# A change to a kernel

A Trainium2 kernel in Tile for eight cores. Each change is traced through the code before it is run; then its result is given, and at the end why.

## The inputs

From the reference program:

~~~python
kernel_name = 'mk_flamingo_gated_d1_seqx_r4_19befd'
~~~

The reference program's inputs, by name, type and shape, before any split over the cores:

~~~text
x: bfloat16 [8, 112, 256]
ctx_768: bfloat16 [8, 375, 192]
g_xattn: bfloat16 [1]
g_ffn: bfloat16 [1]
L0_xattn_Wq: bfloat16 [256, 256]
L0_xattn_bq: bfloat16 [256]
L0_xattn_Wk: bfloat16 [192, 256]
L0_xattn_bk: bfloat16 [256]
L0_xattn_Wv: bfloat16 [192, 256]
L0_xattn_bv: bfloat16 [256]
L0_xattn_Wo: bfloat16 [256, 256]
L0_xattn_bo: bfloat16 [256]
L0_ffn_wg: bfloat16 [256, 8]
L0_ffn_W: bfloat16 [8, 256, 256]
L0_ffn_b: bfloat16 [8, 256]
~~~

## The kernel

This version passes the check below.

~~~python
from concourse import mybir, bass
from concourse.libnrt import PhysicalAddress, get_dma_mask_from_physical, logical_to_physical_core_id
F32 = mybir.dt.float32
BF = mybir.dt.bfloat16
I32 = mybir.dt.int32
A = mybir.AluOpType
ACT = mybir.ActivationFunctionType
X = mybir.AxisListType.X
CORES = ("core_a", "core_b", "hbm")
NT, NK, D, DC, H, HD, E = 112, 375, 256, 192, 16, 16, 8
KP = 125
SAFE_SCORE = 64.0
RUNS = ((0, 56), (56, 112))
NODE = 128
def route_to_rank0(arm):
    rank = arm.logical % 8
    node = arm.node_id_4 & 1
    dst = logical_to_physical_core_id(arm.logical - rank, node, trn_type="TRN2")
    mask = get_dma_mask_from_physical(arm.pa.phys, dst)
    return rank, PhysicalAddress.from_phys(dst), mask
def route_mask(arm, r):
    src = logical_to_physical_core_id(arm.logical + r, arm.node_id_4 & 1, trn_type="TRN2")
    return get_dma_mask_from_physical(src, arm.pa.phys)
def input_shard_spec():
    return {
        "x": (CORES, None, None),
        "ctx_768": (CORES, None, None),
        "L0_ffn_W": (CORES, None, None),
    }
def kernel(tc, ins, outs):
    nc = tc.nc
    groups = [list(range(8))]
    out = outs[0]
    V, S, G, T = nc.vector, nc.scalar, nc.gpsimd, nc.tensor
    ET = mybir.EngineType
    with tc.sbuf_pool(name="sb", bufs=1) as sb, tc.psum_pool(name="ps", bufs=1) as ps, \
            tc.manual_schedule():
        def t(shape, dt, name):
            return sb.tile(shape, dt, name=name)
        def misc(shape, dt, name):
            return ps.tile(shape, dt, name=name, tag="misc", bufs=2)
        def bank(shape, dt, name):
            return ps.tile(shape, dt, name=name, tag="aps", bufs=2)
        ctx_sb = t([KP, 3, DC], BF, "ctx_sb")
        x_ext = t([NT + 1, D], BF, "x_ext")
        wk_sb = t([97, 2, D], BF, "wk_sb")
        wv_sb = t([97, 2, D], BF, "wv_sb")
        wq_sb = t([128, 2, D], BF, "wq_sb")
        bq_sb = t([128, D], BF, "bq_sb")
        wo_sb = t([128, 2, D], BF, "wo_sb")
        w_own = t([128, 2, D], BF, "w_own")
        wt_own = t([128, 2, D], BF, "wt_own")
        wt_all = t([128, E, 2, D], BF, "wt_all")
        wg_sb = t([128, 2, E], BF, "wg_sb")
        b_sb = t([128, D], BF, "b_sb")
        g_bf = t([128, 2], BF, "g_bf")
        warm = t([128, 128], BF, "warm")
        ones = t([128, 128], BF, "ones")
        V.memset(warm[:], 0.0)
        V.memset(ones[:], 1.0)
        V.memset(bq_sb[:], 0.0)
        nc.sync.dma_start(out=x_ext[0:NT, :], in_=ins["x"][0])
        nc.sync.dma_start(out=ctx_sb[:], in_=ins["ctx_768"][0].rearrange("(p c) d -> p c d", c=3))
        nc.sync.dma_start(out=wk_sb[0:96, :, :], in_=ins["L0_xattn_Wk"].rearrange("(c p) n -> p c n", c=2))
        nc.sync.dma_start(out=wq_sb[:], in_=ins["L0_xattn_Wq"].rearrange("(c p) n -> p c n", c=2))
        nc.sync.dma_start(out=bq_sb[0:1, :], in_=ins["L0_xattn_bq"][:].unsqueeze(0))
        nc.sync.dma_start(out=x_ext[NT:NT + 1, :], in_=ins["L0_xattn_bo"][:].unsqueeze(0))
        nc.sync.dma_start(out=wk_sb[96:97, 1, :], in_=ins["L0_xattn_bk"][:].unsqueeze(0))
        nc.sync.dma_start(out=wv_sb[0:96, :, :], in_=ins["L0_xattn_Wv"].rearrange("(c p) n -> p c n", c=2))
        nc.sync.dma_start(out=wv_sb[96:97, 1, :], in_=ins["L0_xattn_bv"][:].unsqueeze(0))
        nc.sync.dma_start(out=w_own[:], in_=ins["L0_ffn_W"][0].rearrange("(c p) h -> p c h", c=2))
        nc.sync.dma_start(out=g_bf[:, 0:1], in_=ins["g_xattn"][:].unsqueeze(0).broadcast_to([128, 1]))
        nc.sync.dma_start(out=g_bf[:, 1:2], in_=ins["g_ffn"][:].unsqueeze(0).broadcast_to([128, 1]))
        wo_v = ins["L0_xattn_Wo"].rearrange("(g k r i) n -> r g i k n", g=2, k=2, r=2)
        for j in range(4):
            nc.sync.dma_start(out=wo_sb[32 * j:32 * j + 32, :, :], in_=wo_v[j // 2, j % 2])
        nc.sync.dma_start(out=wg_sb[:], in_=ins["L0_ffn_wg"].rearrange("(c p) e -> p c e", c=2))
        ident = t([128, 128], BF, "ident")
        quarter = t([128, 8], BF, "quarter")
        hm = t([128, 8], BF, "hm")
        par = t([128, 2], F32, "par")
        v_aug = t([KP, 3, H + 3, 17], BF, "v_aug")
        ctxT = t([97, 2, NK], BF, "ctxT")
        qblk = t([128, 2, 8, NT], BF, "qblk")
        eps = t([NT + 1, 1], F32, "eps")
        inv_d = t([128, 1], BF, "inv_d")
        ind2 = t([128, 1], F32, "ind2")
        identx = t([NT + 1, NT], BF, "identx")
        iota8 = t([NT, E], mybir.dt.uint32, "iota8")
        steps = t([NT, 15], BF, "steps")
        before = t([NT, 9], BF, "before")
        tri = t([NT, 128], BF, "tri")
        S.add_instruction(mybir.InstLoadActFuncSet(name=nc.get_next_instruction_name(), act_func_set_id=6))
        V.memset(quarter[:], 0.25)
        V.memset(identx[:], 1.0)
        V.memset(eps[:], 1e-5)
        V.memset(inv_d[:], -1.0 / D)
        V.memset(ctxT[96:97, 1, :], 1.0)
        V.memset(v_aug[:, :, :, 16:17], 1.0)
        ohT = t([128, NT], BF, "ohT")
        ohs = t([NT, 128], BF, "ohs")
        V.memset(ohs[:], 0.0)
        V.memset(b_sb[:], 0.0)
        nc.sync.dma_start(out=b_sb[0:E, :], in_=ins["L0_ffn_b"][:])
        x1cT = t([128, 2, 128], BF, "x1cT")
        V.memset(x1cT[:, :, NT:128], 0.0)
        V.memset(steps[:, 0:7], 1.0)
        V.memset(before[:, 8:9], 1.0)
        V.memset(steps[:, 7:15], 0.0)
        G.affine_select(out=ident[:], in_=ones[:], pattern=[[-1, 128]], compare_op=A.is_equal,
                        fill=0.0, base=0, channel_multiplier=1)
        G.affine_select(out=hm[:], in_=quarter[:], pattern=[[-16, 8]], compare_op=A.is_ge,
                        fill=0.0, base=0, channel_multiplier=1)
        G.affine_select(out=hm[:], in_=hm[:], pattern=[[16, 8]], compare_op=A.is_ge,
                        fill=0.0, base=15, channel_multiplier=-1)
        G.affine_select(out=identx[0:NT, :], in_=ones[0:NT, 0:NT], pattern=[[-1, NT]], compare_op=A.is_equal,
                        fill=0.0, base=0, channel_multiplier=1)
        G.memset(qblk[:], 0.0)
        G.tensor_scalar(out=ind2[:], in0=ident[:, NT:NT + 1], scalar1=-2.0, scalar2=None, op0=A.mult)
        G.iota(iota8[:], [[1, E]], base=0, channel_multiplier=0)
        G.affine_select(out=tri[:], in_=ones[0:NT, :], pattern=[[1, 128]], compare_op=A.is_gt,
                        fill=0.0, base=0, channel_multiplier=-1)
        pid = G.partition_id()
        fin_all = t([NT, 8, D], BF, "fin_all")
        G.memset(fin_all[:], 0.0)
        expT = t([KP, 12, 464], BF, "expT")
        G.memset(expT[:, :, 448:464], 0.0)
        G.tensor_copy(out=before[:, 0:8], in_=steps[:, bass.ds(7 - pid, 8)])
        wps = ps.tile([128, 128], F32, name="wps", tag="st", bufs=4)
        for n in [32] * 16 + [64] * 12 + [128] * 12:
            T.matmul(wps[:, 0:n], warm[:], warm[:, 0:n], start=True, stop=True)
        kT = t([128, 2, NK], BF, "kT")
        qT = t([128, 2, NT], BF, "qT")
        attn = t([NT, D], BF, "attn")
        attnT = t([128, 2, NT], BF, "attnT")
        rec = t([NT, H], F32, "rec")
        xn = t([NT, D], BF, "xn")
        xc = t([NT + 1, D], BF, "xc")
        xt = t([NT + 1, D], BF, "xt")
        xnT = t([128, 2, NT], BF, "xnT")
        nm1 = t([NT + 1, 1], F32, "nm1")
        bo_scr = t([NT + 1, D], BF, "bo_scr")
        km = t([128, 2], F32, "km")
        qm = t([128, 2], F32, "qm")
        kq = t([128, 2], BF, "kq")
        mm = t([1, 1], F32, "mm")
        safe = t([1, 1], I32, "safe")
        st1 = t([NT + 1, 6], F32, "st1")
        mv1 = t([NT + 1, 2], F32, "mv1")
        rs1 = t([NT, 1], F32, "rs1")
        V.bn_stats(out=st1[0:NT, :], in_=x_ext[0:NT, :])
        V.bn_aggr(out=mv1[0:NT, :], in_=st1[0:NT, :])
        S.activation(out=rs1[:], in_=mv1[0:NT, 1:2], func=ACT.Ln, bias=eps[0:NT, :])
        S.activation(out=rs1[:], in_=rs1[:], func=ACT.Exp, scale=-0.5)
        V.tensor_reduce(out=par[:], in_=hm[:].rearrange("p (r a) -> p a r", a=2), axis=X, op=A.add)
        V.memset(v_aug[:, :, H:H + 3, 0:16], 0.0)
        cps = []
        for hc in range(2):
            cp = misc([96, 3, 128], BF, "cps")
            cps.append(cp)
            for c in range(3):
                T.transpose(cp[:, c, 0:KP], ctx_sb[:, c, 96 * hc:96 * hc + 96], ident[0:KP, 0:KP])
        S.copy(out=ctxT[0:96, 0, :].rearrange("p (c k) -> p c k", c=3), in_=cps[0][:, :, 0:KP])
        V.tensor_scalar(out=xn[:], in0=x_ext[0:NT, :], scalar1=mv1[0:NT, 0:1], scalar2=rs1[:], op0=A.subtract,
                        op1=A.mult)
        S.activation(out=bo_scr[96:NT + 1, :], in_=x_ext[96:NT + 1, :], func=ACT.Copy, scale=1.0 / D,
                     accum_out=mv1[96:NT + 1, 0:1])
        V.tensor_copy(out=ctxT[0:96, 1, :].rearrange("p (c k) -> p c k", c=3), in_=cps[1][:, :, 0:KP])
        xps = ps.tile([128, 2, 128], BF, name="xps", tag="st", bufs=4)
        qps = [ps.tile([128, NT], F32, name="qps", tag="st", bufs=4) for _ in range(2)]
        for g in range(2):
            T.matmul(qps[g][:], bq_sb[:, 128 * g:128 * g + 128], ones[:, 0:NT], start=True, stop=False)
        for c in range(2):
            T.transpose(xps[:, c, 0:NT], xn[:, 128 * c:128 * c + 128], ident[0:NT, 0:NT])
        V.tensor_copy(out=xnT[:], in_=xps[:, :, 0:NT])
        kps = []
        def kproj(g, c):
            cs = slice(128 * g, 128 * g + 128)
            if c == 0:
                kps.append(misc([128, NK], F32, "kps"))
                T.matmul(kps[g][:], wk_sb[0:96, 0, cs], ctxT[0:96, 0, :], start=True, stop=False)
            else:
                T.matmul(kps[g][:], wk_sb[0:97, 1, cs], ctxT[0:97, 1, :], start=False, stop=True)
        def qproj(g):
            cs = slice(128 * g, 128 * g + 128)
            T.matmul(qps[g][:], wq_sb[:, 0, cs], xnT[:, 0, :], start=False, stop=False)
            T.matmul(qps[g][:], wq_sb[:, 1, cs], xnT[:, 1, :], start=False, stop=True)
        vpss, wpss = {}, {}
        def vproj_mm(c):
            vps = bank([KP, D], F32, "vps") if c < 2 else misc([KP, D], F32, "vps")
            ks = slice(KP * c, KP * c + KP)
            T.matmul(vps[:], ctxT[0:96, 0, ks], wv_sb[0:96, 0, :], start=True, stop=False)
            T.matmul(vps[:], ctxT[0:97, 1, ks], wv_sb[0:97, 1, :], start=False, stop=True)
            vpss[c] = vps
        def vproj_out(c):
            vps = vpss[c]
            V.tensor_copy(out=v_aug[:, c, 0:H, 0:16], in_=vps[:].rearrange("p (h d) -> p h d", h=H))
        def qmask(eng, r):
            p = slice(32 * r, 32 * r + 32)
            if eng is G:
                for g in range(2):
                    G.tensor_tensor(out=qblk[p, g, 2 * r:2 * r + 2, :],
                                    in0=qT[p, g, :].unsqueeze(1).broadcast_to([32, 2, NT]),
                                    in1=par[p, :].unsqueeze(2).broadcast_to([32, 2, NT]), op=A.mult)
                return
            for a in range(2):
                eng.tensor_scalar(out=qblk[p, 0:2, 2 * r + a, :], in0=qT[p, 0:2, :], scalar1=par[p, a:a + 1],
                                  scalar2=None, op0=A.mult)
        sts = {}
        def scores(i):
            r = i // 3
            sts[i] = ps.tile([KP, 512], F32, name="st", tag="st", bufs=4)
            for n in range(2):
                g, c = divmod(2 * (i % 3) + n, 3)
                T.matmul(sts[i][:, 224 * n:224 * n + 224], kT[:, g, KP * c:KP * c + KP],
                         qblk[:, g, 2 * r:2 * r + 2, :], start=True, stop=True)
        def exps(i):
            S.activation(out=expT[:, i, 0:448], in_=sts[i][:, 0:448], func=ACT.Exp)
        def pv(ap, i, cols=64):
            r = i // 3
            first, last = (0, 5) if r < 2 else (3 * r, 3 * r + 2)
            for n in range(2):
                g, c = divmod(2 * (i % 3) + n, 3)
                for a in range(2):
                    o = 224 * n + a * NT
                    h = 8 * g + 2 * r + a
                    T.matmul(ap[:, (4 * r if r < 2 else 0) + 2 * g + a, 0:cols], expT[:, i, o:o + 128],
                             v_aug[:, c, h:h + 4, :].rearrange("p h d -> p (h d)")[:, 0:cols],
                             start=(i == first and n == 0 and a == 0), stop=(i == last and n == 1 and a == 1))
        def inverse(ap, j, m):
            V.reciprocal(out=rec[:, j:j + m], in_=ap[0:NT, :, 16])
        def scale(ap, j, m):
            V.tensor_tensor(out=attn[:, 16 * j:16 * (j + m)].rearrange("p (j d) -> p j d", j=m), in0=ap[0:NT, :, 0:16],
                            in1=rec[:, j:j + m].unsqueeze(2).broadcast_to([NT, m, 16]), op=A.mult)
        def attn_transpose(k, tag, eng=None):
            tp = ps.tile([128, NT], BF, name="tp", tag=tag, bufs=4 if tag == "st" else 2)
            T.transpose(tp[:], attn[:, 128 * k:128 * k + 128], ident[0:NT, 0:NT])
            if eng is S:
                S.copy(out=attnT[:, k, :], in_=tp[:])
            else:
                V.tensor_copy(out=attnT[:, k, :], in_=tp[:])
        def own_weights_t(hc):
            wpss[hc] = misc([128, 2, 128], BF, "wps")
            for c in range(2):
                T.transpose(wpss[hc][:, c, :], w_own[:, c, 128 * hc:128 * hc + 128], ident[:])
        def own_weights_out(hc):
            V.tensor_copy(out=wt_own[:, hc, :].rearrange("p (c f) -> p c f", c=2), in_=wpss[hc][:])
        tg = t([128, 2], F32, "tg")
        sc_x = t([128, 1], F32, "sc_x")
        wo_t = t([128, 2, D], BF, "wo_t")
        wo_c = t([128, 2, D], BF, "wo_c")
        wom = t([128, 2], F32, "wom")
        tgx, tgf = tg[:, 0:1], tg[:, 1:2]
        def out_weights(k):
            V.scalar_tensor_tensor(out=wo_t[:, k, :], in0=wo_sb[:, k, :], scalar=tgx,
                                   in1=inv_d[:].broadcast_to([128, D]), op0=A.mult, op1=A.mult,
                                   accum_out=wom[:, k:k + 1])
            G.tensor_scalar(out=wo_c[:, k, :], in0=wo_t[:, k, :], scalar1=-float(D), scalar2=wom[:, k:k + 1],
                            op0=A.mult, op1=A.add)
        kproj(0, 0)
        kproj(0, 1)
        qproj(0)
        qproj(1)
        kproj(1, 0)
        kproj(1, 1)
        vproj_mm(0)
        S.copy(out=kT[:, 0, 0:2 * KP], in_=kps[0][:, 0:2 * KP])
        for g in range(2):
            V.tensor_tensor(out=qblk[0:32, g, 0:2, :], in0=qps[g][0:32, :].unsqueeze(1).broadcast_to([32, 2, NT]),
                            in1=par[0:32, :].unsqueeze(2).broadcast_to([32, 2, NT]), op=A.mult)
        S.copy(out=kT[:, 0, 2 * KP:NK], in_=kps[0][:, 2 * KP:NK])
        S.copy(out=kT[:, 1, :], in_=kps[1][:])
        V.tensor_copy(out=qT[:, 0, :], in_=qps[0][:])
        V.tensor_copy(out=qT[:, 1, :], in_=qps[1][:])
        scores(0)
        exps(0)
        S.activation(out=tg[:], in_=g_bf[:], func=ACT.Exp, scale=2.0)
        vproj_mm(1)
        scores(1)
        exps(1)
        qmask(V, 1)
        qmask(G, 2)
        qmask(G, 3)
        vproj_mm(2)
        scores(2)
        exps(2)
        vproj_out(0)
        vproj_out(1)
        own_weights_t(0)
        scores(3)
        exps(3)
        vproj_out(2)
        scores(4)
        exps(4)
        aA = bank([128, 8, 64], F32, "aA")
        pv(aA, 0)
        own_weights_out(0)
        V.tensor_scalar(out=tg[:], in0=tg[:], scalar1=1e30, scalar2=1.0, op0=A.min, op1=A.add)
        scores(5)
        exps(5)
        pv(aA, 1)
        own_weights_t(1)
        V.tensor_reduce(out=qm[:], in_=qT[:], axis=X, op=A.max, apply_absolute_value=True)
        V.reciprocal(out=tg[:], in_=tg[:])
        scores(6)
        exps(6)
        own_weights_out(1)
        with tc.collective(replica_groups=groups, shared_outs=[wt_all[:]], sems=1) as cc:
            inc = cc.remote_dma_broadcast_einops(wt_all[:], wt_own[:], remote_sem=cc.sems[0],
                                                 repeat="R p c f -> S p R c f")
            cc.wait_inc(cc.sems[0], inc, acquire=[wt_all[:]])
        G.tensor_scalar(out=sc_x[:], in0=ind2[:], scalar1=tg[:, 0:1], scalar2=1.0, op0=A.mult, op1=A.add)
        G.tensor_scalar(out=nm1[:], in0=mv1[:, 0:1], scalar1=sc_x[0:NT + 1, :], scalar2=-1.0, op0=A.mult, op1=A.mult)
        G.tensor_scalar(out=tg[:], in0=tg[:], scalar1=-2.0, scalar2=1.0, op0=A.mult, op1=A.add)
        pv(aA, 2)
        scores(7)
        exps(7)
        V.tensor_reduce(out=km[:], in_=kT[:], axis=X, op=A.max, apply_absolute_value=True)
        G.tensor_scalar(out=xc[:], in0=x_ext[:], scalar1=sc_x[0:NT + 1, :], scalar2=nm1[:], op0=A.mult, op1=A.add)
        G.tensor_scalar(out=xt[:], in0=x_ext[:], scalar1=sc_x[0:NT + 1, :], scalar2=-1.0 / D, op0=A.mult, op1=A.mult)
        pv(aA, 3)
        scores(8)
        exps(8)
        V.tensor_tensor(out=kq[:], in0=km[:], in1=qm[:], op=A.mult)
        out_weights(0)
        pv(aA, 4)
        scores(9)
        exps(9)
        pv(aA, 5)
        scores(10)
        exps(10)
        gps = misc([128, 2, 8], F32, "gps")
        for g in range(2):
            T.matmul(gps[:, g, :], kq[:, g:g + 1].broadcast_to([128, 128]), hm[:], start=True, stop=True)
        V.tensor_reduce(out=mm[:], in_=gps[0:1, :, :], axis=mybir.AxisListType.XY, op=A.max)
        V.tensor_scalar(out=safe[:], in0=mm[:], scalar1=SAFE_SCORE, scalar2=None, op0=A.is_lt)
        out_weights(1)
        aB = bank([128, 4, 64], F32, "aB")
        pv(aB, 6)
        scores(11)
        exps(11)
        aC = ps.tile([128, 4, 64], F32, name="aC", tag="st", bufs=4)
        for i in range(7, 9):
            pv(aB, i)
        ok = nc.values_load(safe[0:1, 0:1], min_val=0, max_val=1)
        with tc.If(ok == 0, preferred_fallthrough_block=False):
            for r, j in [(r, j) for r in range(4) for j in range(4)]:
                g, a = divmod(j, 2)
                sc = misc([NT, 512], F32, "sc")
                T.matmul(sc[:, 0:NK], qblk[:, g, 2 * r + a, :], kT[:, g, :], start=True, stop=True)
                nm = sb.tile([NT, 1], F32, name="nm", tag="nm", bufs=2)
                pr = sb.tile([NT, NK], BF, name="pr", tag="pr", bufs=2)
                V.tensor_reduce(out=nm[:], in_=sc[:, 0:NK], axis=X, op=A.max, negate=True)
                S.activation(out=pr[:], in_=sc[:, 0:NK], func=ACT.Exp, bias=nm[:])
                pt = misc([128, 3, 128], BF, "pt")
                for c in range(3):
                    T.transpose(pt[0:KP, c, 0:NT], pr[:, KP * c:KP * c + KP], ident[0:NT, 0:NT])
                for c in range(3):
                    s, o = 3 * g + c, a * NT
                    V.tensor_copy(out=expT[:, 3 * r + s // 2, 224 * (s % 2) + o:224 * (s % 2) + o + NT],
                                  in_=pt[0:KP, c, 0:NT])
            for i in range(9):
                pv(aA if i < 6 else aB, i)
        x1 = t([NT, D], F32, "x1")
        sq = t([NT, D], BF, "sq")
        ssq = t([NT, 1], F32, "ssq")
        rs2 = t([NT, 1], F32, "rs2")
        y_sb = t([NT, E, D], BF, "y_sb")
        oh = t([NT, E], BF, "oh")
        ohf = t([NT, E], F32, "ohf")
        lnv = t([NT, 1], F32, "lnv")
        sd2 = t([NT, 1], F32, "sd2")
        oh_all = t([NT, 8, E], BF, "oh_all")
        og = t([NT, 1], F32, "og")
        mine = t([NT, 9, E], F32, "mine")
        pos = t([NT, 1], F32, "pos")
        mx = t([NT, 8], F32, "mx")
        ix = t([NT, 8], mybir.dt.uint32, "ix")
        lgm = t([NT, E], F32, "lgm")
        tgr = t([NT, 1], F32, "tgr")
        ex = t([NT, E], F32, "ex")
        es = t([NT, 1], F32, "es")
        coef = t([NT, 1], F32, "coef")
        kj = t([NT, 9, E], F32, "kj")
        fin = t([NT, D], BF, "fin")
        for i in range(9, 12):
            pv(aC, i, 17)
        inverse(aA, 0, 8)
        inverse(aB, 8, 4)
        scale(aA, 0, 8)
        scale(aB, 8, 4)
        inverse(aC, 12, 4)
        scale(aC, 12, 4)
        xT_ps = [misc([128, NT], F32, "xT_ps") for _ in range(2)]
        def outT(c, k):
            cs = slice(128 * c, 128 * c + 128)
            T.matmul(xT_ps[c][:], wo_c[:, k, cs], attnT[:, k, :], start=False, stop=(k == 1))
        x1c_ps = bank([NT, D], F32, "x1c_ps")
        x1_ps = bank([NT, D], F32, "x1_ps")
        T.matmul(x1c_ps[:], identx[:], xc[:], start=True, stop=False)
        for c in range(2):
            T.matmul(xT_ps[c][:], xc[:, 128 * c:128 * c + 128], identx[:], start=True, stop=False)
        attn_transpose(0, "st", S)
        attn_transpose(1, "st")
        T.matmul(x1_ps[:], identx[:], xt[:], start=True, stop=False)
        outT(0, 0)
        outT(1, 0)
        T.matmul(x1c_ps[:], attnT[:, 0, :], wo_c[:, 0, :], start=False, stop=False)
        outT(0, 1)
        outT(1, 1)
        V.tensor_copy(out=x1cT[:, 0, 0:NT], in_=xT_ps[0][:])
        S.copy(out=x1cT[:, 1, 0:NT], in_=xT_ps[1][:])
        T.matmul(x1c_ps[:], attnT[:, 1, :], wo_c[:, 1, :], start=False, stop=True)
        T.matmul(x1_ps[:], attnT[:, 0, :], wo_t[:, 0, :], start=False, stop=False)
        T.matmul(x1_ps[:], attnT[:, 1, :], wo_t[:, 1, :], start=False, stop=True)
        S.activation(out=sq[:], in_=x1c_ps[:], func=ACT.Square, accum_out=ssq[:])
        S.activation(out=lnv[:], in_=ssq[:], func=ACT.Ln, scale=1.0 / D, bias=eps[0:NT, :])
        S.activation(out=rs2[:], in_=lnv[:], func=ACT.Exp, scale=-0.5)
        S.activation(out=sd2[:], in_=lnv[:], func=ACT.Exp, scale=0.5)
        lg_ps = ps.tile([128, E], F32, name="lg", tag="st", bufs=4)
        lg = lg_ps[0:NT, :]
        for c in range(2):
            T.matmul(lg_ps[:], x1cT[:, c, :], wg_sb[:, c, :], start=(c == 0), stop=(c == 1))
        V.max(out=mx[:], in_=lg)
        V.max_index(out=ix[:], in_max=mx[:], in_values=lg)
        V.tensor_scalar(out=lgm[:], in0=lg, scalar1=mx[:, 0:1], scalar2=None, op0=A.subtract)
        for o in (oh, ohf):
            V.tensor_tensor(out=o[:], in0=iota8[:], in1=ix[:, 0:1].broadcast_to([NT, E]), op=A.is_equal)
        with tc.collective(replica_groups=groups, shared_outs=[oh_all[:]], sems=1) as cc:
            inc = cc.remote_dma_broadcast_einops(oh_all[:], oh[:], remote_sem=cc.sems[0],
                                                 repeat="R p e -> S p R e")
            cc.wait_inc(cc.sems[0], inc, acquire=[oh_all[:]])
        G.tensor_scalar(out=ohs[:, 0:E], in0=oh[:], scalar1=sd2[:], scalar2=None, op0=A.mult)
        G.tensor_scalar(out=tgr[:], in0=tgf[0:NT, :], scalar1=rs2[:], scalar2=None, op0=A.mult)
        G.tensor_tensor(out=mine[:], in0=oh[:].unsqueeze(1).broadcast_to([NT, 9, E]),
                        in1=before[:].unsqueeze(2).broadcast_to([NT, 9, E]), op=A.mult)
        yps, yone = {}, {}
        def ymm(b, cc=(0, 1)):
            if cc[0] == 0:
                yps[b] = ps.tile([NT, 512], F32, name="yps", tag="st", bufs=4)
            for c in cc:
                T.matmul(yps[b][:], x1cT[:, c, 0:NT], wt_all[:, 2 * b:2 * b + 2, c, :], start=(c == 0), stop=(c == 1))
        def ymm1(e, tag, cc=(0, 1)):
            if cc[0] == 0:
                yone[e] = ps.tile([NT, D], F32, name="y1", tag=tag, bufs=4 if tag == "st" else 2)
            for c in cc:
                T.matmul(yone[e][:], x1cT[:, c, 0:NT], wt_all[:, e, c, :], start=(c == 0), stop=(c == 1))
        def y_of(e, n):
            if e in yone:
                return yone[e][:]
            return yps[e // 2][:, 256 * (e % 2):256 * (e % 2 + n)]
        def yact(e):
            S.activation(out=y_sb[:, e, :], in_=y_of(e, 1), func=ACT.Identity, scale=ohf[:, e:e + 1])
        def yvec(e, n):
            V.tensor_tensor(out=y_sb[:, e:e + n, :], in0=y_of(e, n).rearrange("p (e f) -> p e f", e=n),
                            in1=oh[:, e:e + n].unsqueeze(2).broadcast_to([NT, n, D]), op=A.mult)
        def yadd(e, f):
            V.scalar_tensor_tensor(out=y_sb[:, e, :], in0=y_of(e, 1), scalar=ohf[:, e:e + 1], in1=y_sb[:, f, :],
                                   op0=A.mult, op1=A.add)
        ymm(0)
        ymm(1, (0,))
        xm = t([128, 2, NT], BF, "xm")
        ohb = ps.tile([128, NT], BF, name="ohb", tag="st", bufs=4)
        T.transpose(ohb[:], oh[:, 7:8].broadcast_to([NT, 128]), ident[0:NT, 0:NT])
        ymm(1, (1,))
        ymm1(4, "misc")
        otp = ps.tile([128, NT], F32, name="otp", tag="st", bufs=4)
        T.matmul(otp[:], ohs[:], ident[0:NT, 0:NT], start=True, stop=True)
        ymm1(6, "misc")
        ymm1(5, "st", (0,))
        loc = bank([128, 9, E], F32, "loc")
        T.matmul(loc[:, 8, :], tri[:], oh[:], start=True, stop=False)
        T.matmul(loc[:, 0:8, :], ones[0:NT, :], oh_all[:], start=False, stop=True)
        ymm1(5, "st", (1,))
        yvec(0, 2)
        S.activation(out=x1[:], in_=x1_ps[:], func=ACT.Copy, scale=-float(D))
        S.activation(out=ex[:], in_=lgm[:], func=ACT.Exp, scale=rs2[:], accum_out=es[:])
        yact(2)
        S.copy(out=ohT[:], in_=otp[:])
        yact(3)
        yact(6)
        G.tensor_tensor(out=y_sb[:, 0, :], in0=y_sb[:, 0, :], in1=y_sb[:, 2, :], op=A.add)
        V.reciprocal(out=es[:], in_=es[:])
        V.tensor_tensor(out=xm[:], in0=x1cT[:, :, 0:NT], in1=ohb[:].unsqueeze(1).broadcast_to([128, 2, NT]), op=A.mult)
        yadd(4, 1)
        V.tensor_tensor(out=og[:], in0=es[:], in1=tgr[:], op=A.mult)
        sel = bank([NT, D], F32, "sel")
        def pick(e, stop=False):
            T.matmul(sel[:], ident[0:NT, 0:NT], y_sb[:, e, :], start=False, stop=stop)
        for c in range(2):
            T.matmul(sel[:], xm[:, c, :], wt_all[:, 7, c, :], start=(c == 0), stop=False)
        T.matmul(sel[:], ohT[:], b_sb[:], start=False, stop=False)
        pick(3)
        pick(0)
        pick(6)
        V.scalar_tensor_tensor(out=kj[:], in0=loc[0:NT, :, :], scalar=1.0, in1=mine[:], op0=A.mult, op1=A.mult,
                               accum_out=pos[:])
        yadd(5, 4)
        V.tensor_scalar(out=coef[:], in0=pos[:], scalar1=float(NT), scalar2=og[:], op0=A.is_lt, op1=A.mult)
        pick(5, True)
        V.scalar_tensor_tensor(out=fin[:], in0=sel[:], scalar=coef[:], in1=x1[:], op0=A.mult, op1=A.add)
        nc.sync.dma_start(out=out[0], in_=fin[:])
        with tc.collective(replica_groups=groups, shared_outs=[fin_all[:]], sems=len(RUNS)) as cc:
            for arm in tc.SwitchCoreId([ET.Pool], n=NODE):
                rank, pa, mask = route_to_rank0(arm)
                if rank == 0:
                    total = sum(bin(route_mask(arm, r)).count("1") for r in range(1, 8))
                    cc.wait_entry_barrier(synchronizes=[fin_all[:]])
                    for j, (lo, hi) in enumerate(RUNS):
                        cc.wait_inc(cc.sems[j], total, acquire=[fin_all[lo:hi]])
                else:
                    for j, (lo, hi) in enumerate(RUNS):
                        cc.remote_dma(fin_all[lo:hi, rank, :], fin[lo:hi, :], remote_sem=cc.sems[j], pid=pa.pnc,
                                      routing_id=pa.rid, dma_engine_mask=mask)
        for lo, hi in RUNS:
            nc.sync.dma_start(out=out[1:8, lo:hi].rearrange("b s d -> s b d"), in_=fin_all[lo:hi, 1:8, :])
~~~

## The check

Each version is built for the chip and then run in the instruction-level simulator with its race detector on. The run must end, and the outputs must be finite and agree with the reference within bounds. A version can fail by a data race, a semaphore race, a deadlock, NaN or inf, wrong values, a read of memory that it has not written, or a refusal by the build. The simulator fills memory that was never written with NaN and refuses most reads of bytes that still belong to an earlier tile. Tile gives a tile its slot at its first write; tiles of one tag take their slots in the order in which the code first writes them, while other ready work may be reordered; a deadlock over slots is found when the kernel is built.

## Change 1, to the kernel above

~~~diff
--- before.py
+++ after.py
@@ -243,8 +243,8 @@
             wpss[hc] = misc([128, 2, 128], BF, "wps")
             for c in range(2):
                 T.transpose(wpss[hc][:, c, :], w_own[:, c, 128 * hc:128 * hc + 128], ident[:])
-        def own_weights_out(hc):
-            V.tensor_copy(out=wt_own[:, hc, :].rearrange("p (c f) -> p c f", c=2), in_=wpss[hc][:])
+        def own_weights_out(hc, eng=None):
+            (eng or V).tensor_copy(out=wt_own[:, hc, :].rearrange("p (c f) -> p c f", c=2), in_=wpss[hc][:])
         tg = t([128, 2], F32, "tg")
         sc_x = t([128, 1], F32, "sc_x")
         wo_t = t([128, 2, D], BF, "wo_t")
@@ -304,7 +304,7 @@
         V.reciprocal(out=tg[:], in_=tg[:])
         scores(6)
         exps(6)
-        own_weights_out(1)
+        own_weights_out(1, G)
         with tc.collective(replica_groups=groups, shared_outs=[wt_all[:]], sems=1) as cc:
             inc = cc.remote_dma_broadcast_einops(wt_all[:], wt_own[:], remote_sem=cc.sems[0],
                                                  repeat="R p c f -> S p R c f")
@@ -327,14 +327,14 @@
         scores(9)
         exps(9)
         pv(aA, 5)
-        scores(10)
-        exps(10)
         gps = misc([128, 2, 8], F32, "gps")
         for g in range(2):
             T.matmul(gps[:, g, :], kq[:, g:g + 1].broadcast_to([128, 128]), hm[:], start=True, stop=True)
         V.tensor_reduce(out=mm[:], in_=gps[0:1, :, :], axis=mybir.AxisListType.XY, op=A.max)
         V.tensor_scalar(out=safe[:], in0=mm[:], scalar1=SAFE_SCORE, scalar2=None, op0=A.is_lt)
         out_weights(1)
+        scores(10)
+        exps(10)
         aB = bank([128, 4, 64], F32, "aB")
         pv(aB, 6)
         scores(11)
~~~

### Trace

1. The hunks in order.
   - Hunk 1: `own_weights_out(hc, eng=None)` now issues `tensor_copy` on `(eng or V)`. It reads `wpss[hc]`, a PSUM tile of tag "misc" (bufs=2), and writes `wt_own[:, hc, :]` in SBUF.
   - Hunk 2: the second call becomes `own_weights_out(1, G)`, so the copy of `wpss[1]` goes to the engine bound to `G`.
   - Hunk 3: `scores(10)` and `exps(10)` move below the `gps` matmuls, the `mm` and `safe` reductions and `out_weights(1)`. This touches tag "st" (bufs=4), tag "misc", `expT[:, 10, :]`, and the issue order on T.

2. Hunk 1, default path. `own_weights_out(0)` passes no engine, so `(None or V)` gives `V`. `V, S, G, T = nc.vector, nc.scalar, nc.gpsimd, nc.tensor` makes that VectorE, which reads `wpss[0]` in PSUM as before. Does `(eng or V)` pick V by mistake when G is passed? G is an engine object. Nothing printed gives it a false truth value, and `qmask` compares the same object with `eng is G`. The second call takes `nc.gpsimd`.

3. Hunk 2, operands. `own_weights_t(1)` runs `wpss[hc] = misc([128, 2, 128], BF, "wps")`. `misc` is `ps.tile(shape, dt, name=name, tag="misc", bufs=2)`, and `ps` comes from `tc.psum_pool(name="ps", bufs=1)`. The two transposes write it from TensorE, whose only output is PSUM. So `in_=wpss[1][:]` is a PSUM operand, 128 partitions by 256 bf16. The output `wt_own[:, 1, :]` is SBUF, bf16, 256 elements per partition, with matching shapes on both sides. Is a PSUM source legal for GpSimd? The Trainium skill's PSUM page says GpSimd has neither read nor write access to PSUM, and that any GpSimd op with a PSUM operand fails the back end's verifier ("GPSIMD Instructions cannot access PSUM"). That is an illegal operand on every schedule.

4. Could something turn the call into a legal one? The engine is named explicitly as `nc.gpsimd`, not left to an automatic pick, and the kernel runs under `tc.manual_schedule()`. No SBUF staging copy stands between `wpss[1]` and the call. The other G instructions give a comparison. `qmask(G, 2)` and `qmask(G, 3)` read `qT` and `par` in SBUF and write `qblk` in SBUF. `out_weights` on G reads `wo_t` and `wom`, both from `t(...)`. `ohs`, `tgr` and `mine` use SBUF operands, and `G.tensor_tensor` on `y_sb` does too. None of them reads a PSUM tile, so the changed copy is the only one of its kind.

5. Hunk 2, order. The broadcast of `wt_own` follows the copy in the code and reads both halves. Were the copy legal, Tile would order it by the tile's accesses. Slots of "misc" are then: `wpss[0]` in one, `wpss[1]` in the other, then `gps` takes the slot of `wpss[0]`, released after `own_weights_out(0)`. No cycle arises there.

6. Hunk 3, slots of "st". Each `sts[i]` is first written in `scores(i)` and last read by `exps(i)`. `sts[10]` needs the slot of `sts[6]`, whose reader `exps(6)` was issued long before. After the move the order is still 9, 10, 11, then `aC`. `aC` takes the slot of `sts[8]`, read by `exps(8)`. The order of first writes in the tag is unchanged.

7. Hunk 3, data. `scores(10)` has `r = 10 // 3 = 3` and reads `qblk[:, g, 6:8, :]` and `kT`, both written earlier. The `gps` matmuls read `kq`, written after `scores(8)`, and `hm`. `expT[:, 10, 0:448]` is next read by `pv(aC, 10, 17)`, well after both positions. `gps` is read by V in `mm`, and `safe` follows. TensorE waits for `kq` before `scores(10)` now, but `kq` depends on `km` and `qm`, from `kT` and `qT` only, so no wait leads back to `scores(10)`. `out_weights(1)` reads `wo_sb` and `tgx`, independent of it. Hunk 3 closes as a reorder of independent work.

8. `aB` and `aA` share the "aps" tag with `vps` 0 and 1, and nothing in the diff alters that order. The fallback block under `tc.If(ok == 0...)` still comes after `exps(11)`.

9. Weighing. One fault stands: the GpSimd copy from the PSUM tile `wpss[1]`. It does not depend on timing and is met at build time, ahead of any simulated race or value. The forecast is that the build refuses the kernel for an operand the hardware rules do not allow.

Verdict before the run: the build refuses it (chance of passing: 2 in 100).

### Result

The version was refused by the build.

~~~text
ValueError: I-358 (InstTensorCopy): ins[0], tensor 'wps_349', is in PSUM, which the Pool engine (nc.gpsimd) cannot read or write, and the compiler refuses it. Issue this instruction on nc.vector or nc.scalar, or give it a tensor in SBUF
~~~

## Trying a fix

Step 3 found this fault: `ins[0]`, tensor 'wps_349', is the PSUM tile `wpss[1]`, and `own_weights_out(1, G)` puts its InstTensorCopy on nc.gpsimd. The repair needs an engine that reads PSUM; `S` does, and still takes the copy off `V`.

~~~diff
--- before.py
+++ after.py
@@ -245,5 +245,5 @@
                 T.transpose(wpss[hc][:, c, :], w_own[:, c, 128 * hc:128 * hc + 128], ident[:])
         def own_weights_out(hc, eng=None):
-            (eng or V).tensor_copy(out=wt_own[:, hc, :].rearrange("p (c f) -> p c f", c=2), in_=wpss[hc][:])
+            (S.copy if eng is S else V.tensor_copy)(out=wt_own[:, hc, :].rearrange("p (c f) -> p c f", c=2), in_=wpss[hc][:])
         tg = t([128, 2], F32, "tg")
         sc_x = t([128, 1], F32, "sc_x")
@@ -305,5 +305,5 @@
         scores(6)
         exps(6)
-        own_weights_out(1, G)
+        own_weights_out(1, S)
         with tc.collective(replica_groups=groups, shared_outs=[wt_all[:]], sems=1) as cc:
             inc = cc.remote_dma_broadcast_einops(wt_all[:], wt_own[:], remote_sem=cc.sems[0],
~~~

ScalarE may read the bf16 PSUM tile, and `S.copy` already does so in `attn_transpose`. The copy falls between `exps(6)` and `exps(7)` and waits only for the transposes of `own_weights_t(1)`, issued before `scores(6)`, so no cycle arises. Slots and space stay as they were. The moved `scores(10)` reaches the check for the first time; `gps` waits for `kq`, which needs nothing from it. A pass is likely. Chance of passing: 94 in 100.

The patched version passed the check.

The pass confirms that a copy of `wpss[1]` on `nc.scalar` builds and gives right values in the simulator; the patched version was not run on a chip. The patch cures the fault by taking the copy with its PSUM operand off GpSimd. It gives up running this copy on GpSimd and puts it in ScalarE's queue between `exps(6)` and `exps(7)`. Leaving the call on `V` would also be legal. The moved `scores(10)` passed together with the patch.

## Why change 1 failed

The deciding rule is that GpSimd can neither read nor write PSUM, whatever the order of the instructions; it comes from the Trainium skill's PSUM page. Before the change, both calls of `own_weights_out` ran on `V`, which may read PSUM, and that protected the same source. The destination `wt_own` is in SBUF and plays no part.

On a chip. The build refuses this version, so no program exists and nothing reaches a chip.

The trace in hindsight. The forecast was right. Step 3 decided it by following `wpss[1]` from `misc` to `ps` and applying the PSUM rule to the named engine.

Recounted: "misc" is first written in the order `cps`, `cps`, `kps`, `kps`, the third `vps`, `wpss[0]`, `wpss[1]`, `gps`, so with two slots `gps` does follow `wpss[0]`. In "st", `sts[10]` follows `sts[6]` and `aC` follows `sts[8]`.

The message settles step 2's question about `(eng or V)`, since it names `nc.gpsimd`. The refusal did not test the moved `scores(10)` and `exps(10)` of steps 6 and 7. The patched version keeps that move and passed, which agrees with both steps.

To carry over. When a change moves an instruction to `nc.gpsimd`, trace each of its operands back to the pool that made it; a source that TensorE has just written is in PSUM, which that engine cannot access.
